# A change to a kernel

A Trainium2 kernel in Tile for eight cores. Each change is traced through the code before it is run; then its result is given, and at the end why.

## The inputs

From the reference program:

~~~python
kernel_name = 'mk_xattn_seq_d2_seqx_r2_f21963'
~~~

The reference program's inputs, by name, type and shape, before any split over the cores:

~~~text
x: bfloat16 [4, 1024, 512]
ctx_1024: bfloat16 [4, 1024, 512]
L0_xattn_Wq: bfloat16 [512, 512]
L0_xattn_bq: bfloat16 [512]
L0_xattn_Wk: bfloat16 [512, 512]
L0_xattn_bk: bfloat16 [512]
L0_xattn_Wv: bfloat16 [512, 512]
L0_xattn_bv: bfloat16 [512]
L0_xattn_Wo: bfloat16 [512, 512]
L0_xattn_bo: bfloat16 [512]
L0_xattn_gamma: bfloat16 [512]
L0_xattn_beta: bfloat16 [512]
L1_xattn_gamma: bfloat16 [512]
L1_xattn_beta: bfloat16 [512]
~~~

## The kernel

This version passes the check below.

~~~python
from concourse import bass, mybir
from concourse.masks import make_identity
from concourse.replica_groups import get_cc_xor_peer_info
BF = mybir.dt.bfloat16
FH = mybir.dt.float16
F32 = mybir.dt.float32
AF = mybir.ActivationFunctionType
ALU = mybir.AluOpType
ET = mybir.EngineType
SCALE = 1.0 / (32.0 ** 0.5)
def input_shard_spec():
    tok = (("core_a", "core_b"), "hbm", None)
    return {"x": tok, "ctx_1024": tok}
def kernel(tc, ins, outs):
    nc = tc.nc
    out = outs[0].rearrange("b s d -> (b s) d")
    out_r = out.rearrange("(r t p) d -> p r t d", r=8, p=128)
    x_in = ins["x"].rearrange("o (t p) d -> p (o t) d", p=128)
    c_in = ins["ctx_1024"].rearrange("o (t p) d -> p (o t) d", p=128)
    W = {k: ins["L0_xattn_W" + k].rearrange("(t p) d -> p t d", p=128) for k in "qkvo"}
    with (
        tc.sbuf_pool(name="cst", bufs=1) as cst,
        tc.sbuf_pool(name="pp", bufs=12) as pp,
        tc.sbuf_pool(name="yp", bufs=4) as yp,
        tc.sbuf_pool(name="pq", bufs=4) as pq,
        tc.sbuf_pool(name="wk", bufs=2) as wk,
        tc.psum_pool(name="ps_s", bufs=3) as ps_s,
        tc.psum_pool(name="ps_o", bufs=1) as ps_o,
        tc.psum_pool(name="ps_m", bufs=1) as ps_m,
    ):
        def c(shape, dt, name):
            return cst.tile(shape, dt, name=name)
        xn = c([128, 4, 512], BF, "xn")
        cn = c([128, 4, 512], BF, "cn")
        wn = {k: c([128, 4, 512], BF, "wn" + k) for k in "qkvo"}
        wT = {k: c([128, 4, 512], BF, "wT" + k) for k in "qkvo"}
        xT = c([128, 4, 512], BF, "xT")
        cT = c([128, 4, 512], BF, "cT")
        QT = [c([128, 512], FH, f"QT{i}") for i in range(4)]
        KA = [c([128, 512], FH, f"KA{i}") for i in range(4)]
        KB = [c([128, 512], FH, f"KB{i}") for i in range(4)]
        V0 = c([128, 4 * 528 + 16], BF, "V0")
        V1 = c([128, 4 * 528 + 16], BF, "V1")
        KV0 = c([128, 4, 512], BF, "KV0")
        KV1 = c([128, 2, 512], BF, "KV1")
        KV2 = c([128, 2, 512], BF, "KV2")
        ks0 = c([128, 512], F32, "ks0")
        ks1 = c([128, 512], F32, "ks1")
        bqk = c([8, 128], BF, "bqk")
        bT = c([128, 8], F32, "bT")
        rows = {n: c([128, 512], BF, "r_" + n) for n in ("bv", "bo", "g0", "b0", "g1", "b1")}
        xb = c([128, 4, 512], F32, "xb")
        ident = c([128, 128], BF, "ident")
        idh = c([128, 128], FH, "idh")
        ones = c([128, 128], BF, "ones")
        avg = c([128, 128], BF, "avg")
        ek = c([128, 4, 512], F32, "ek")
        khi = c([128, 4, 512], BF, "khi")
        khl = c([128, 2, 512], BF, "khl")
        fin = c([128, 4, 512], BF, "fin")
        gat = [c([128, 7, 512], BF, f"gat{i}") for i in range(4)]
        eps = c([128, 1], F32, "eps")
        mhalf = c([128, 1], F32, "mhalf")
        OT = c([128, 4, 4, 128], FH, "OT")
        coll = tc.collective(replica_groups=[list(range(8))],
                             shared_outs=[k[:] for k in KB] + [V1[:], KV1[:], KV2[:], ks1[:]] + [g[:] for g in gat],
                             sems=11)
        with coll as cc, tc.manual_schedule(engines={ET.PE, ET.Activation, ET.DVE, ET.Pool, ET.SP}):
            s_k0, s_k, s_v, s_kv, s_k2, s_k3, s_kvb = cc.sems[0:7]
            s_out = cc.sems[7:11]
            sp, ac = nc.sync.dma_start, nc.scalar.dma_start
            sp(out=wn["k"][:, 0:1, :], in_=W["k"][:, 0:1, :])
            ac(out=cn[:, 0:2, :], in_=c_in[:, 0:2, :])
            sp(out=wn["q"][:, 0:1, :], in_=W["q"][:, 0:1, :])
            ac(out=bqk[0:4, :], in_=ins["L0_xattn_bq"].rearrange("(a p) -> a p", p=128))
            ac(out=bqk[4:8, :], in_=ins["L0_xattn_bk"].rearrange("(a p) -> a p", p=128))
            sp(out=xn[:, 0:2, :], in_=x_in[:, 0:2, :])
            sp(out=cn[:, 2:4, :], in_=c_in[:, 2:4, :])
            sp(out=wn["v"][:], in_=W["v"])
            sp(out=xn[:, 2:4, :], in_=x_in[:, 2:4, :])
            sp(out=rows["bv"][:], in_=ins["L0_xattn_bv"][:].partition_broadcast(128))
            sp(out=wn["k"][:, 1:4, :], in_=W["k"][:, 1:4, :])
            sp(out=wn["q"][:, 1:4, :], in_=W["q"][:, 1:4, :])
            sp(out=wn["o"][:], in_=W["o"])
            for n, k in (("bo", "L0_xattn_bo"), ("g0", "L0_xattn_gamma"), ("b0", "L0_xattn_beta"),
                         ("g1", "L1_xattn_gamma"), ("b1", "L1_xattn_beta")):
                sp(out=rows[n][:], in_=ins[k][:].partition_broadcast(128))
            make_identity(nc, ident[:])
            nc.gpsimd.tensor_scalar(out=idh[:], in0=ident[:], scalar1=1.0, scalar2=0.0, op0=ALU.mult, op1=ALU.add)
            nc.gpsimd.memset(ones[:], 1.0)
            nc.gpsimd.memset(avg[:], 1.0 / 128)
            V0v = V0[:, 0:2112].rearrange("p (k h d) -> p k h d", k=4, d=33)
            nc.gpsimd.memset(V0v[:, :, :, 32:33], 1.0)
            nc.gpsimd.memset(V0[:, 2112:2128], 0.0)
            nc.gpsimd.memset(eps[:], 1e-5)
            nc.gpsimd.memset(mhalf[:], -0.5)
            pools = {"s": ps_s, "o": ps_o, "m": ps_m}
            def copy(e, o, i):
                (nc.vector.tensor_copy if e == "v" else nc.scalar.copy)(o, i)
            def trans(dst, src, t0, t1, e, pl="m"):
                n = (t1 - t0) * 128
                p = pools[pl].tile([128, 4, n], BF, name="tr", tag=pl)
                for t in range(t0, t1):
                    for dc in range(4):
                        nc.tensor.transpose(p[:, dc, (t - t0) * 128:(t - t0 + 1) * 128],
                                            src[:, t, dc * 128:(dc + 1) * 128], ident[:])
                copy(e, dst[:, :, t0 * 128:t1 * 128], p[:])
            def projT(dst, w, src, hg, c0, c1, e, pl="m"):
                bcol = hg + (4 if w == "k" else 0)
                p = pools[pl].tile([128, c1 - c0], F32, name="pj", tag=pl)
                for dc in range(4):
                    nc.tensor.matmul(p[:], lhsT=wT[w][:, dc, hg * 128:(hg + 1) * 128],
                                     rhs=src[:, dc, c0:c1], start=dc == 0, stop=dc == 3)
                if e == "v":
                    nc.vector.tensor_scalar(out=dst[hg][:, c0:c1], in0=p[:], scalar1=bT[:, bcol:bcol + 1],
                                            scalar2=None, op0=ALU.add)
                else:
                    nc.scalar.activation(out=dst[hg][:, c0:c1], in_=p[:], func=AF.Identity,
                                         bias=bT[:, bcol:bcol + 1], scale=1.0)
            def projV(kt, pl):
                p = pools[pl].tile([128, 512], F32, name="pv", tag=pl)
                for dc in range(4):
                    nc.tensor.matmul(p[:], lhsT=cT[:, dc, kt * 128:(kt + 1) * 128], rhs=wT["v"][:, dc, :],
                                     start=dc == 0, stop=dc == 3)
                nc.vector.tensor_tensor(out=V0v[:, kt, :, 0:32], in0=p[:].rearrange("p (h d) -> p h d", d=32),
                                        in1=rows["bv"][:].rearrange("p (h d) -> p h d", d=32), op=ALU.add)
            def pair_send(sem, pairs):
                for arm in tc.SwitchCoreId([ET.Pool], n=256):
                    peer = get_cc_xor_peer_info(arm.logical, 1, node_id_4=arm.node_id_4)
                    for dst, src in pairs:
                        cc.remote_dma(dst, src, remote_sem=sem, pid=peer.peer_pid,
                                      routing_id=peer.peer_routing_id, dma_engine_mask=peer.peer_dma_mask)
                cc.wait_inc(sem, 16 * len(pairs), acquire=[d for d, _ in pairs])
            def kv(dc):
                p = ps_m.tile([128, 512], F32, name="pkv", tag="m")
                for kt in range(4):
                    nc.tensor.matmul(p[:], lhsT=khi[:, kt, dc * 128:(dc + 1) * 128], rhs=cn[:, kt, :],
                                     start=kt == 0, stop=kt == 3)
                nc.vector.tensor_copy(KV0[:, dc, :], p[:])
            def ksum():
                p = ps_m.tile([128, 512], F32, name="pks", tag="m")
                for i in range(2):
                    nc.tensor.matmul(p[:], lhsT=ones[:], rhs=khl[:, i, :], start=i == 0, stop=i == 1)
                nc.vector.tensor_copy(ks0[:], p[:])
            def kvsend_a():
                pair_send(s_kv, [(KV1[:, 0:2], KV0[:, 0:2])])
            def kvsum_a():
                nc.gpsimd.tensor_tensor(out=KV0[:, 0:2], in0=KV0[:, 0:2], in1=KV1[:, 0:2], op=ALU.add)
            def kvsend_b():
                pair_send(s_kvb, [(KV2[:], KV0[:, 2:4]), (ks1[:], ks0[:])])
            def kvsum_b():
                nc.gpsimd.tensor_tensor(out=ks0[:], in0=ks0[:], in1=ks1[:], op=ALU.add)
                nc.gpsimd.tensor_tensor(out=KV0[:, 2:4], in0=KV0[:, 2:4], in1=KV2[:], op=ALU.add)
            def kphi_e(t0, t1):
                nc.scalar.activation(out=ek[:, t0:t1], in_=cn[:, t0:t1], func=AF.Exp)
            def kphi_r(t0, t1):
                nc.scalar.activation(out=khi[:, t0:t1], in_=cn[:, t0:t1], func=AF.Relu)
            def kphi_b(t):
                g = nc.gpsimd
                nc.vector.scalar_tensor_tensor(out=ek[:, t], in0=ek[:, t], scalar=-1.0, in1=khi[:, t],
                                               op0=ALU.add, op1=ALU.min)
                g.tensor_scalar(out=khi[:, t], in0=ek[:, t], scalar1=1.0, scalar2=0.0, op0=ALU.mult, op1=ALU.add)
                if t:
                    g.tensor_tensor(out=ek[:, 0], in0=ek[:, 0], in1=ek[:, t], op=ALU.add)
            def kphi_c():
                g = nc.gpsimd
                g.tensor_scalar(out=khl[:, 0], in0=ek[:, 0], scalar1=1.0, scalar2=0.0, op0=ALU.mult, op1=ALU.add)
                g.tensor_tensor(out=khl[:, 1], in0=ek[:, 0], in1=khl[:, 0], op=ALU.subtract)
            def xbias():
                for t in range(4):
                    nc.gpsimd.tensor_tensor(out=xb[:, t], in0=xn[:, t], in1=rows["bo"][:], op=ALU.add)
            A, B = 0, 1
            steps = []
            def add(hg, q0, nq, side, kts):
                steps.append((hg, q0, nq, [(side, k) for k in kts]))
            def four(hg, q0):
                for sd in (A, B):
                    add(hg, q0, 256, sd, (0, 1)), add(hg, q0, 256, sd, (2, 3))
            for q0 in (0, 256):
                add(0, q0, 256, A, (0, 1)), add(0, q0, 256, A, (2, 3))
            add(0, 0, 256, B, (0, 1)), add(0, 0, 256, B, (2, 3))
            for hg in (1, 2, 3):
                for sd in (A, B):
                    add(hg, 0, 256, sd, (0, 1)), add(hg, 0, 256, sd, (2, 3))
            for q0 in (256, 384):
                add(0, q0, 128, B, (0, 1, 2, 3))
                for hg in (1, 2, 3):
                    add(hg, q0, 128, A, (0, 1, 2, 3)), add(hg, q0, 128, B, (0, 1, 2, 3))
            NS = len(steps)
            Stile, Ptile = {}, {}
            def emitS(n):
                hg, q0, nq, ks_ = steps[n]
                Stile[n] = [ps_s.tile([128, 2, len(ks_), nq], F32, name="S", tag="s") for _ in range(2)]
                for ki, (side, kt) in enumerate(ks_):
                    K = (KA, KB)[side][hg]
                    for h in range(4):
                        r = h * 32
                        nc.tensor.matmul(Stile[n][h // 2][:, h % 2, ki, :],
                                         lhsT=K[r:r + 32, kt * 128:(kt + 1) * 128],
                                         rhs=QT[hg][r:r + 32, q0:q0 + nq],
                                         start=True, stop=True, tile_position=(r, 0))
            def emitE(n):
                hg, q0, nq, ks_ = steps[n]
                Ptile[n] = []
                for i in range(2):
                    P = (pq if n in (2, 3) else pp).tile([128, 2, len(ks_), nq], BF, name="P")
                    nc.scalar.activation(out=P[:], in_=Stile[n][i][:], func=AF.Exp, scale=SCALE)
                    Ptile[n].append(P)
            Ot = {}
            def emitAV(n, qts, first, last, t0):
                hg, q0, nq, ks_ = steps[n]
                nqt = len(qts)
                if first:
                    Ot[0] = ps_o.tile([128, nqt, 4, 48], F32, name="O", tag="o")
                O = Ot[0]
                st = first
                for h in range(4):
                    for ki, (side, kt) in enumerate(ks_):
                        for i, qt in enumerate(qts):
                            nc.tensor.matmul(O[:, i, h, :],
                                             lhsT=Ptile[n][h // 2][:, h % 2, ki, qt * 128:(qt + 1) * 128],
                                             rhs=(V0, V1)[side][:, (kt * 16 + hg * 4 + h) * 33:(kt * 16 + hg * 4 + h) * 33 + 48],
                                             start=st,
                                             stop=last and ki == len(ks_) - 1, skip_group_check=True)
                            st = False
                if last:
                    rc = wk.tile([128, nqt, 4, 1], F32, name="rc", tag=f"rc{nqt}")
                    On = wk.tile([128, nqt, 4, 32], FH, name="On", tag=f"On{nqt}")
                    nc.vector.reciprocal(rc[:], O[:, :, :, 32:33])
                    nc.vector.tensor_tensor(out=On[:], in0=O[:, :, :, 0:32],
                                            in1=rc[:].broadcast_to([128, nqt, 4, 32]), op=ALU.mult)
                    return (hg, t0, nqt, On)
            def emitOT(a, pl="m"):
                hg, t0, nqt, On = a
                pt = pools[pl].tile([128, nqt, 128], FH, name="pt", tag=pl)
                for qt in range(nqt):
                    nc.tensor.transpose(pt[:, qt, :], On[:, qt].rearrange("p h d -> p (h d)"), idh[:])
                nc.vector.tensor_copy(OT[:, hg, t0:t0 + nqt], pt[:])
            def stats(y, key):
                st = wk.tile([128, 6], F32, name="st")
                mv = wk.tile([128, 2], F32, name="mv")
                rs = wk.tile([128, 1], F32, name="rs")
                nc.vector.bn_stats(st[:], y)
                nc.vector.bn_aggr(mv[:], st[:])
                nc.gpsimd.tensor_tensor(out=rs[:], in0=mv[:, 1:2], in1=eps[:], op=ALU.add)
                nc.gpsimd.tensor_tensor(out=rs[:], in0=rs[:], in1=mhalf[:], op=ALU.pow)
                T[key] = (y, mv, rs)
            def apply(key, o, g, b, pool):
                y, mv, rs = T[key]
                if pool:
                    nb = wk.tile([128, 1], F32, name="nb")
                    nc.gpsimd.tensor_scalar(out=nb[:], in0=mv[:, 0:1], scalar1=rs[:], scalar2=-1.0,
                                            op0=ALU.mult, op1=ALU.mult)
                    nc.gpsimd.tensor_scalar(out=y, in0=y, scalar1=rs[:], scalar2=nb[:], op0=ALU.mult, op1=ALU.add)
                    nc.gpsimd.tensor_tensor(out=y, in0=y, in1=rows[g][:], op=ALU.mult)
                    nc.gpsimd.tensor_tensor(out=o, in0=y, in1=rows[b][:], op=ALU.add)
                else:
                    u = yp.tile([128, 512], F32, name="y", tag="y")
                    nc.vector.scalar_tensor_tensor(out=u[:], in0=y, scalar=mv[:, 0:1], in1=rows[g][:],
                                                   op0=ALU.subtract, op1=ALU.mult)
                    nc.vector.scalar_tensor_tensor(out=o, in0=u[:], scalar=rs[:], in1=rows[b][:],
                                                   op0=ALU.mult, op1=ALU.add)
            T = {}
            def po_mm(p, t, hg, start):
                nc.tensor.matmul(p[:], lhsT=OT[:, hg, t], rhs=wT["o"][:, hg, :], start=start, stop=hg == 3,
                                 skip_group_check=True)
            def po_res(p, t):
                nc.tensor.matmul(p[:], lhsT=avg[:], rhs=rows["bo"][:], start=True, stop=False, skip_group_check=True)
                for dc in range(4):
                    nc.tensor.matmul(p[:, dc * 128:(dc + 1) * 128], lhsT=xT[:, dc, t * 128:(t + 1) * 128],
                                     rhs=ident[:], start=False, stop=False, skip_group_check=True)
            def tA(t):
                p = ps_m.tile([128, 512], F32, name="po", tag="m")
                for hg in range(4):
                    po_mm(p, t, hg, hg == 0)
                y = yp.tile([128, 512], F32, name="y", tag="y")
                nc.vector.tensor_tensor(out=y[:], in0=p[:], in1=xb[:, t], op=ALU.add)
                stats(y[:], (t, 0))
            def tB(t, pool=False):
                T[t] = wk.tile([128, 512], F32, name="x1")
                apply((t, 0), T[t][:], "g0", "b0", pool)
            def tC(t):
                T[t, "e"] = wk.tile([128, 512], F32, name="eq")
                T[t, "r"] = wk.tile([128, 512], F32, name="rl")
                nc.scalar.activation(out=T[t, "e"][:], in_=T[t][:], func=AF.Exp)
                nc.vector.tensor_scalar(out=T[t, "r"][:], in0=T[t][:], scalar1=0.0, scalar2=None, op0=ALU.max)
            def tD(t, last=False):
                eq, rl = T[t, "e"], T[t, "r"]
                qb = T[t, "q"] = wk.tile([128, 512], BF, name="qb")
                if last:
                    nc.vector.scalar_tensor_tensor(out=qb[:], in0=eq[:], scalar=-1.0, in1=rl[:], op0=ALU.add, op1=ALU.min)
                nc.vector.scalar_tensor_tensor(out=eq[:], in0=eq[:], scalar=-1.0, in1=rl[:], op0=ALU.add, op1=ALU.min)
                if not last:
                    nc.gpsimd.tensor_scalar(out=qb[:], in0=eq[:], scalar1=1.0, scalar2=0.0, op0=ALU.mult, op1=ALU.add)
            def tail3(t, pl="m"):
                qb = T[t, "q"]
                px = pools[pl].tile([128, 4, 128], BF, name="px", tag=pl)
                for dc in range(4):
                    nc.tensor.transpose(px[:, dc], qb[:, dc * 128:(dc + 1) * 128], ident[:])
                x1T = wk.tile([128, 4, 128], BF, name="x1T")
                nc.vector.tensor_copy(x1T[:], px[:])
                T[t, "x"] = x1T
            def den(t):
                eq = T[t, "e"]
                z = wk.tile([128, 2], F32, name="z")
                T[t, "z"] = z
                nc.vector.scalar_tensor_tensor(out=eq[:], in0=eq[:], scalar=1.0, in1=ks0[:],
                                               op0=ALU.mult, op1=ALU.mult, accum_out=z[:, 0:1])
                nc.vector.tensor_scalar(out=z[:, 1:2], in0=z[:, 0:1], scalar1=1e-6, scalar2=None, op0=ALU.add)
                nc.vector.reciprocal(z[:, 0:1], z[:, 1:2])
            def pa_mm(t, ol="m"):
                pa = pools[ol].tile([128, 512], F32, name="pa", tag=ol)
                T[t, "p"] = pa
                for dc in range(4):
                    nc.tensor.matmul(pa[:], lhsT=T[t, "x"][:, dc], rhs=KV0[:, dc, :], start=dc == 0, stop=dc == 3)
            def tG(t):
                y2 = yp.tile([128, 512], F32, name="y2", tag="y")
                nc.vector.scalar_tensor_tensor(out=y2[:], in0=T[t, "p"][:], scalar=T[t, "z"][:, 0:1], in1=T[t][:],
                                               op0=ALU.mult, op1=ALU.add)
                stats(y2[:], (t, 1))
            def tH(t, pool):
                apply((t, 1), fin[:, t], "g1", "b1", pool)
            def tail_send(t):
                for arm in tc.SwitchCoreId([ET.Pool, ET.SP], n=256):
                    r = arm.logical % 8
                    if r:
                        peer = get_cc_xor_peer_info(arm.logical, r, node_id_4=arm.node_id_4)
                        cc.remote_dma(gat[t][:, r - 1], fin[:, t], remote_sem=s_out[t], pid=peer.peer_pid,
                                      routing_id=peer.peer_routing_id, dma_engine_mask=peer.peer_dma_mask)
                    else:
                        inc = 0
                        for k in range(1, 8):
                            pr = get_cc_xor_peer_info(arm.logical + k, k, node_id_4=arm.node_id_4)
                            inc += bin(pr.peer_dma_mask).count("1")
                        cc.wait_inc(s_out[t], inc, acquire=[gat[t][:]])
                        nc.sync.dma_start(out=out[t * 128:(t + 1) * 128, :], in_=fin[:, t])
                        nc.sync.dma_start(out=out_r[:, 1:8, t, :], in_=gat[t][:])
            zz = c([128, 512], BF, "zz")
            nc.vector.memset(zz[:], 0.0)
            def warm(k, pl="m"):
                p = pools[pl].tile([128, 512], F32, name="wm", tag=pl)
                for _ in range(k):
                    nc.tensor.matmul(p[:], lhsT=zz[:, 0:128], rhs=zz[:], start=True, stop=True)
            warm(5, "o")
            trans(wT["k"], wn["k"], 0, 1, "v", "m")
            warm(1, "o")
            trans(cT, cn, 0, 2, "v", "s")
            kphi_e(0, 2)
            trans(wT["q"], wn["q"], 0, 1, "a", "o")
            trans(xT, xn, 0, 2, "v", "s")
            pb = ps_m.tile([128, 8], BF, name="pb", tag="m")
            nc.tensor.transpose(pb[:], bqk[:], ident[0:8, 0:8])
            nc.vector.tensor_copy(bT[:], pb[:])
            projT(KA, "k", cT, 0, 0, 256, "v", "s")
            kphi_e(2, 4)
            kphi_r(0, 2)
            projT(QT, "q", xT, 0, 0, 256, "a", "o")
            trans(cT, cn, 2, 4, "v", "s")
            emitS(0)
            kphi_r(2, 4)
            L = lambda f, *a, **k: (lambda: f(*a, **k))
            pend, P3 = [], {}
            def ot(pl="m"):
                for a in pend:
                    emitOT(a, pl)
                pend.clear()
            b2, lo, hi = (0, 1), (0,), (1,)
            order = [(0, [(n, b2) for n in (0, 1, 4, 5)])]
            order += [(0, [(n, b2) for n in range(6 + 4 * i, 10 + 4 * i)]) for i in range(3)]
            for t, qs, base in ((2, lo, 18), (3, hi, 25)):
                order.append((t, [(2, qs), (3, qs), (base, lo)]))
                order += [(t, [(base + 1 + 2 * i, lo), (base + 2 + 2 * i, lo)]) for i in range(3)]
            seq = [(n, qs, i == 0, i == len(g) - 1, t) for t, g in order for i, (n, qs) in enumerate(g)]
            def av():
                r = emitAV(*seq.pop(0))
                if r:
                    pend.append(r)
            def last_po():
                P3[0] = ps_s.tile([128, 512], F32, name="po3", tag="s")
                po_res(P3[0], 3)
                po_mm(P3[0], 3, 0, False)
            def proj(w, hg, pl, c0=0, c1=512):
                if w == "k":
                    return L(projT, KA, "k", cT, hg, c0, c1, "v", pl)
                return L(projT, QT, "q", xT, hg, c0, c1, "v", pl)
            def wtr(w, t0, t1, pl):
                return L(trans, wT[w], wn[w], t0, t1, "v", pl)
            PRE = {
                0: [L(trans, xT, xn, 2, 4, "v", "m"), proj("k", 0, "o", 256, 512),
                    L(pair_send, s_k0, [(KB[0][:], KA[0][:])])],
                1: [proj("q", 0, "m", 256, 512)],
            }
            POST = {
                0: [wtr("v", 0, 2, "o")],
                1: [wtr("v", 2, 4, "o"), wtr("k", 1, 2, "m")],
                2: [L(projV, 0, "o"), wtr("q", 1, 2, "m")],
                3: [proj("k", 1, "o"), L(pair_send, s_k, [(KB[1][:], KA[1][:])]), proj("q", 1, "m", 0, 256)],
                4: [L(projV, 1, "o"), L(projV, 2, "m")],
                5: [L(projV, 3, "o"), L(pair_send, s_v, [(V1[:], V0[:])]), wtr("k", 2, 4, "m")],
                6: [av, proj("k", 2, "m"), av, L(pair_send, s_k2, [(KB[2][:], KA[2][:])])],
                7: [av, wtr("q", 2, 4, "m"), L(xbias)],
                8: [proj("q", 2, "m", 0, 256), av, L(kphi_b, 0)],
                9: [ot, av, av, wtr("o", 0, 2, "m"), L(kphi_b, 1)],
                10: [av, proj("k", 3, "m"), L(pair_send, s_k3, [(KB[3][:], KA[3][:])]), L(kphi_b, 2)],
                11: [av, proj("q", 3, "m", 0, 256), L(kphi_b, 3)],
                12: [ot, av, av, wtr("o", 2, 4, "m"), L(kphi_c)],
                13: [av, L(kv, 0)],
                14: [av, L(kv, 1)],
                15: [ot, av, L(kv, 2), L(kvsend_a)],
                16: [av, L(kv, 3), L(kvsum_a)],
                17: [av, proj("q", 1, "m", 256, 512), L(ksum), L(kvsend_b)],
                18: [av, proj("q", 2, "m", 256, 512), L(kvsum_b)],
                19: [ot, av, av, av, L(tA, 0)],
                20: [ot, av, proj("q", 3, "m", 256, 512), L(tB, 0, True)],
                21: [av, L(tA, 1)],
                22: [ot, av, L(tB, 1, True), L(warm, 1)],
                23: [av, L(tC, 0), L(warm, 2)],
                24: [ot, av, L(tD, 0), L(tC, 1), L(warm, 1)],
                25: [av, L(tail3, 0), L(den, 0), L(tD, 1)],
                26: [ot, av, av, av, L(tA, 2)],
                27: [ot, av, L(pa_mm, 0), L(tG, 0), L(tB, 2), L(den, 1)],
                28: [av, L(tail3, 1), L(tC, 2), L(tH, 0, True), L(tail_send, 0)],
                29: [ot, av, L(pa_mm, 1), L(tD, 2), L(tG, 1)],
                30: [av, L(pa_mm, 2), L(den, 2), L(tH, 1, True), L(tail_send, 1), L(tG, 2)],
                31: [ot, av, L(last_po), L(tH, 2, True)],
                32: [av],
            }
            PRE[30] = [L(tail3, 2)]
            for n in range(NS + 1):
                if n < NS:
                    emitE(n)
                for f_ in PRE.get(n, ()):
                    f_()
                if n + 1 < NS:
                    emitS(n + 1)
                for f_ in POST.get(n, ()):
                    f_()
                if n == 31:
                    for hg in (1, 2):
                        po_mm(P3[0], 3, hg, False)
            ot("s")
            assert not seq
            po_mm(P3[0], 3, 3, False)
            warm(10, "o")
            tail_send(2)
            stats(P3[0][:], (3, 0))
            y, mv, rs = T[3, 0]
            u = yp.tile([128, 512], F32, name="y", tag="y")
            x1 = T[3] = wk.tile([128, 512], F32, name="x1")
            eq = T[3, "e"] = wk.tile([128, 512], F32, name="eq")
            rl = wk.tile([128, 512], F32, name="rl")
            qb = wk.tile([128, 512], BF, name="qb")
            x1T = wk.tile([128, 4, 128], BF, name="x1T")
            H = [slice(0, 256), slice(256, 512)]
            nc.vector.scalar_tensor_tensor(out=u[:], in0=y, scalar=mv[:, 0:1], in1=rows["g0"][:],
                                           op0=ALU.subtract, op1=ALU.mult)
            for h in H:
                nc.vector.scalar_tensor_tensor(out=x1[:, h], in0=u[:, h], scalar=rs[:], in1=rows["b0"][:, h],
                                               op0=ALU.mult, op1=ALU.add)
            for h in H:
                nc.scalar.activation(out=eq[:, h], in_=x1[:, h], func=AF.Exp)
                nc.scalar.activation(out=rl[:, h], in_=x1[:, h], func=AF.Relu)
            for i, h in enumerate(H):
                nc.vector.scalar_tensor_tensor(out=qb[:, h], in0=eq[:, h], scalar=-1.0, in1=rl[:, h],
                                               op0=ALU.add, op1=ALU.min)
                px = pools["sm"[i]].tile([128, 2, 128], BF, name="px", tag="sm"[i])
                for dc in range(2):
                    nc.tensor.transpose(px[:, dc], qb[:, i * 256 + dc * 128:i * 256 + (dc + 1) * 128], ident[:])
                copy("va"[i], x1T[:, 2 * i:2 * i + 2], px[:])
            nc.vector.scalar_tensor_tensor(out=eq[:], in0=eq[:], scalar=-1.0, in1=rl[:], op0=ALU.add, op1=ALU.min)
            den(3)
            y2 = yp.tile([128, 512], F32, name="y2", tag="y")
            st2 = wk.tile([128, 2, 6], F32, name="st2")
            pas = [pools["so"[i]].tile([128, 256], F32, name="pa", tag="so"[i]) for i in range(2)]
            for i, h in enumerate(H):
                for dc in range(4):
                    nc.tensor.matmul(pas[i][:], lhsT=x1T[:, dc], rhs=KV0[:, dc, h], start=dc == 0, stop=dc == 3)
                nc.vector.scalar_tensor_tensor(out=y2[:, h], in0=pas[i][:], scalar=T[3, "z"][:, 0:1], in1=x1[:, h],
                                               op0=ALU.mult, op1=ALU.add)
                nc.vector.bn_stats(st2[:, i], y2[:, h])
            mv = wk.tile([128, 2], F32, name="mv")
            rs = wk.tile([128, 1], F32, name="rs")
            nc.vector.bn_aggr(mv[:], st2[:])
            nc.gpsimd.tensor_tensor(out=rs[:], in0=mv[:, 1:2], in1=eps[:], op=ALU.add)
            nc.gpsimd.tensor_tensor(out=rs[:], in0=rs[:], in1=mhalf[:], op=ALU.pow)
            T[3, 1] = (y2[:], mv, rs)
            tH(3, False)
            tail_send(3)
~~~

## The check

Each version is built for the chip and then run in the instruction-level simulator with its race detector on. The run must end, and the outputs must be finite and agree with the reference within bounds. A version can fail by a data race, a semaphore race, a deadlock, NaN or inf, wrong values, a read of memory that it has not written, or a refusal by the build. The simulator fills memory that was never written with NaN and refuses most reads of bytes that still belong to an earlier tile. Tile gives a tile its slot at its first write; tiles of one tag take their slots in the order in which the code first writes them, while other ready work may be reordered; a deadlock over slots is found when the kernel is built.

## Change 1, to the kernel above

~~~diff
--- before.py
+++ after.py
@@ -4,10 +4,14 @@
 BF = mybir.dt.bfloat16
 FH = mybir.dt.float16
 F32 = mybir.dt.float32
+I32 = mybir.dt.int32
+U8 = mybir.dt.uint8
 AF = mybir.ActivationFunctionType
 ALU = mybir.AluOpType
 ET = mybir.EngineType
 SCALE = 1.0 / (32.0 ** 0.5)
+Q2MAX, K2MAX = 256.0, 450.0
+E_ = 2.718281828459045
 def input_shard_spec():
     tok = (("core_a", "core_b"), "hbm", None)
     return {"x": tok, "ctx_1024": tok}
@@ -61,13 +65,22 @@
         gat = [c([128, 7, 512], BF, f"gat{i}") for i in range(4)]
         eps = c([128, 1], F32, "eps")
         mhalf = c([128, 1], F32, "mhalf")
+        blk = c([128, 4], BF, "blk")
+        econ = c([128, 1], F32, "econ")
+        cnt = c([128, 8], BF, "cnt")
+        cnt1 = c([128, 4], BF, "cnt1")
+        tot = c([128, 1], F32, "tot")
+        flag = c([128, 1], I32, "flag")
+        msk = c([128, 512], U8, "msk")
+        OSL = c([128, 4, 2, 128], FH, "OSL")
         OT = c([128, 4, 4, 128], FH, "OT")
         coll = tc.collective(replica_groups=[list(range(8))],
-                             shared_outs=[k[:] for k in KB] + [V1[:], KV1[:], KV2[:], ks1[:]] + [g[:] for g in gat],
-                             sems=11)
+                             shared_outs=[k[:] for k in KB] + [V1[:], KV1[:], KV2[:], ks1[:]] + [g[:] for g in gat] + [cnt1[:]],
+                             sems=12)
         with coll as cc, tc.manual_schedule(engines={ET.PE, ET.Activation, ET.DVE, ET.Pool, ET.SP}):
             s_k0, s_k, s_v, s_kv, s_k2, s_k3, s_kvb = cc.sems[0:7]
             s_out = cc.sems[7:11]
+            s_c = cc.sems[11]
             sp, ac = nc.sync.dma_start, nc.scalar.dma_start
             sp(out=wn["k"][:, 0:1, :], in_=W["k"][:, 0:1, :])
             ac(out=cn[:, 0:2, :], in_=c_in[:, 0:2, :])
@@ -94,6 +107,12 @@
             nc.gpsimd.memset(V0[:, 2112:2128], 0.0)
             nc.gpsimd.memset(eps[:], 1e-5)
             nc.gpsimd.memset(mhalf[:], -0.5)
+            nc.gpsimd.memset(econ[:], E_)
+            nc.gpsimd.memset(blk[:], 0.0)
+            for j in range(4):
+                nc.gpsimd.memset(blk[32 * j:32 * j + 32, j:j + 1], 1.0)
+            nc.gpsimd.memset(msk[:], 0)
+            nc.gpsimd.memset(OSL[:], 0.0)
             pools = {"s": ps_s, "o": ps_o, "m": ps_m}
             def copy(e, o, i):
                 (nc.vector.tensor_copy if e == "v" else nc.scalar.copy)(o, i)
@@ -236,6 +255,80 @@
                 for qt in range(nqt):
                     nc.tensor.transpose(pt[:, qt, :], On[:, qt].rearrange("p h d -> p (h d)"), idh[:])
                 nc.vector.tensor_copy(OT[:, hg, t0:t0 + nqt], pt[:])
+            def sq(src, key):
+                SQ[key] = wk.tile([128, 512], BF, name="sq", tag="qb")
+                nc.gpsimd.tensor_tensor(out=SQ[key][:], in0=src[:], in1=src[:], op=ALU.mult)
+            def count(key, col, lim):
+                p = ps_m.tile([128, 4, 4], F32, name="nr", tag="m")
+                for t in range(4):
+                    nc.tensor.matmul(p[:, t], lhsT=SQ[key][:, t * 128:(t + 1) * 128], rhs=blk[:],
+                                     start=t == 0, stop=t == 3, skip_group_check=True)
+                j = wk.tile([128, 16], BF, name="junk")
+                nc.vector.scalar_tensor_tensor(out=j[:], in0=p[:].rearrange("p a b -> p (a b)"), scalar=lim,
+                                               in1=ones[:, 0:16], op0=ALU.is_le, op1=ALU.mult,
+                                               accum_out=cnt[:, col:col + 1])
+            def csend():
+                pair_send(s_c, [(cnt1[:], cnt[:, 0:4])])
+            def decide():
+                p = ps_m.tile([128, 12], F32, name="nt", tag="m")
+                nc.tensor.matmul(p[:, 0:8], lhsT=ones[:], rhs=cnt[:], start=True, stop=False, skip_group_check=True)
+                nc.tensor.matmul(p[:, 8:12], lhsT=ones[:], rhs=cnt1[:], start=False, stop=True, skip_group_check=True)
+                nc.vector.reduce_sum(tot[:], p[:], axis=mybir.AxisListType.X)
+                nc.vector.tensor_scalar(out=flag[:], in0=tot[:], scalar1=12 * 2048 - 0.5, scalar2=None, op0=ALU.is_lt)
+            def slow_unit(t, hg):
+                O = ps_o.tile([128, 1, 4, 48], F32, name="O", tag="o")
+                for h in range(4):
+                    r = h * 32
+                    mx = wk.tile([128, 3], F32, name="mx")
+                    def s_mm(side):
+                        S = ps_m.tile([128, 512], F32, name="Ss", tag="m")
+                        nc.tensor.matmul(S[:], lhsT=QT[hg][r:r + 32, t * 128:(t + 1) * 128],
+                                         rhs=(KA, KB)[side][hg][r:r + 32, :], start=True, stop=True,
+                                         tile_position=(r, 0))
+                        return S
+                    for side in (0, 1):
+                        S = s_mm(side)
+                        nc.vector.reduce_max(mx[:, side:side + 1], S[:], axis=mybir.AxisListType.X)
+                    nc.vector.tensor_scalar(out=mx[:, 2:3], in0=mx[:, 0:1], scalar1=mx[:, 1:2], scalar2=-1.0,
+                                            op0=ALU.max, op1=ALU.mult)
+                    for side in (0, 1):
+                        S = s_mm(side)
+                        u = wk.tile([128, 512], F32, name="eq")
+                        P = wk.tile([128, 512], BF, name="qb")
+                        PT = wk.tile([128, 4, 128], BF, name="x1T")
+                        nc.vector.tensor_scalar(out=u[:], in0=S[:], scalar1=mx[:, 2:3], scalar2=SCALE,
+                                                op0=ALU.add, op1=ALU.mult)
+                        nc.gpsimd.tensor_tensor(out=P[:], in0=econ[:].broadcast_to([128, 512]), in1=u[:], op=ALU.pow)
+                        pt = ps_m.tile([128, 4, 128], BF, name="px", tag="m")
+                        for kt in range(4):
+                            nc.tensor.transpose(pt[:, kt], P[:, kt * 128:(kt + 1) * 128], ident[:])
+                        nc.vector.tensor_copy(PT[:], pt[:])
+                        for kt in range(4):
+                            v = (kt * 16 + hg * 4 + h) * 33
+                            nc.tensor.matmul(O[:, 0, h, :], lhsT=PT[:, kt], rhs=(V0, V1)[side][:, v:v + 48],
+                                             start=h == 0 and side == 0 and kt == 0, stop=side == 1 and kt == 3,
+                                             skip_group_check=True)
+                rc = wk.tile([128, 1, 4, 1], F32, name="rc", tag="rc1")
+                On = wk.tile([128, 1, 4, 32], FH, name="On", tag="On1")
+                nc.vector.reciprocal(rc[:], O[:, :, :, 32:33])
+                nc.vector.tensor_tensor(out=On[:], in0=O[:, :, :, 0:32],
+                                        in1=rc[:].broadcast_to([128, 1, 4, 32]), op=ALU.mult)
+                pt = ps_m.tile([128, 128], FH, name="pt", tag="m")
+                nc.tensor.transpose(pt[:], On[:].rearrange("p a h d -> p (a h d)"), idh[:])
+                nc.vector.tensor_copy(OT[:, hg, t] if t < 2 else OSL[:, hg, t - 2], pt[:])
+            def guard():
+                idx = {e: nc.engines[e].value_load(flag[0:1, 0:1], min_val=0, max_val=1)
+                       for e in (ET.PE, ET.DVE, ET.Pool)}
+                for arm in tc.Switch(idx, 2, hint="guard"):
+                    if arm:
+                        nc.vector.memset(msk[:], 1)
+                        for t in range(4):
+                            for hg in range(4):
+                                slow_unit(t, hg)
+            def merge(t, a, b):
+                nc.vector.copy_predicated(OT[:, a:b, t], msk[:, 0:(b - a) * 128].rearrange("p (a b) -> p a b", b=128),
+                                          OSL[:, a:b, t - 2])
+            SQ = {}
             def stats(y, key):
                 st = wk.tile([128, 6], F32, name="st")
                 mv = wk.tile([128, 2], F32, name="mv")
@@ -378,6 +471,7 @@
             def last_po():
                 P3[0] = ps_s.tile([128, 512], F32, name="po3", tag="s")
                 po_res(P3[0], 3)
+                merge(3, 0, 3)
                 po_mm(P3[0], 3, 0, False)
             def proj(w, hg, pl, c0=0, c1=512):
                 if w == "k":
@@ -393,31 +487,32 @@
             POST = {
                 0: [wtr("v", 0, 2, "o")],
                 1: [wtr("v", 2, 4, "o"), wtr("k", 1, 2, "m")],
-                2: [L(projV, 0, "o"), wtr("q", 1, 2, "m")],
+                2: [L(projV, 0, "o"), wtr("q", 1, 2, "m"), L(sq, KA[0], "k0")],
                 3: [proj("k", 1, "o"), L(pair_send, s_k, [(KB[1][:], KA[1][:])]), proj("q", 1, "m", 0, 256)],
-                4: [L(projV, 1, "o"), L(projV, 2, "m")],
+                4: [L(projV, 1, "o"), L(projV, 2, "m"), L(sq, KA[1], "k1")],
                 5: [L(projV, 3, "o"), L(pair_send, s_v, [(V1[:], V0[:])]), wtr("k", 2, 4, "m")],
-                6: [av, proj("k", 2, "m"), av, L(pair_send, s_k2, [(KB[2][:], KA[2][:])])],
-                7: [av, wtr("q", 2, 4, "m"), L(xbias)],
-                8: [proj("q", 2, "m", 0, 256), av, L(kphi_b, 0)],
+                6: [av, proj("k", 2, "m"), av, L(count, "k0", 0, K2MAX), L(sq, QT[0], "q0"),
+                    L(pair_send, s_k2, [(KB[2][:], KA[2][:])])],
+                7: [av, wtr("q", 2, 4, "m"), L(count, "k1", 1, K2MAX), L(sq, KA[2], "k2")],
+                8: [proj("q", 2, "m", 0, 256), av, L(kphi_b, 0), L(count, "q0", 4, Q2MAX)],
                 9: [ot, av, av, wtr("o", 0, 2, "m"), L(kphi_b, 1)],
                 10: [av, proj("k", 3, "m"), L(pair_send, s_k3, [(KB[3][:], KA[3][:])]), L(kphi_b, 2)],
-                11: [av, proj("q", 3, "m", 0, 256), L(kphi_b, 3)],
-                12: [ot, av, av, wtr("o", 2, 4, "m"), L(kphi_c)],
-                13: [av, L(kv, 0)],
-                14: [av, L(kv, 1)],
-                15: [ot, av, L(kv, 2), L(kvsend_a)],
-                16: [av, L(kv, 3), L(kvsum_a)],
-                17: [av, proj("q", 1, "m", 256, 512), L(ksum), L(kvsend_b)],
-                18: [av, proj("q", 2, "m", 256, 512), L(kvsum_b)],
-                19: [ot, av, av, av, L(tA, 0)],
-                20: [ot, av, proj("q", 3, "m", 256, 512), L(tB, 0, True)],
-                21: [av, L(tA, 1)],
-                22: [ot, av, L(tB, 1, True), L(warm, 1)],
+                11: [av, proj("q", 3, "m", 0, 256), L(count, "k2", 2, K2MAX), L(sq, KA[3], "k3"), L(kphi_b, 3)],
+                12: [ot, av, av, wtr("o", 2, 4, "m")],
+                13: [av, proj("q", 1, "m", 256, 512), L(sq, QT[1], "q1"), L(count, "k3", 3, K2MAX)],
+                14: [av, proj("q", 2, "m", 256, 512), L(csend), L(sq, QT[2], "q2"), L(count, "q1", 5, Q2MAX)],
+                15: [ot, av, proj("q", 3, "m", 256, 512), L(sq, QT[3], "q3"), L(kphi_c), L(count, "q2", 6, Q2MAX)],
+                16: [av, L(kv, 0), L(count, "q3", 7, Q2MAX)],
+                17: [av, L(kv, 1), L(kvsend_a), L(xbias)],
+                18: [av, L(kv, 2), L(decide)],
+                19: [ot, L(guard), av, av, av, L(tA, 0)],
+                20: [ot, av, L(kv, 3), L(ksum), L(kvsend_b), L(tB, 0, True)],
+                21: [av, L(tA, 1), L(kvsum_a)],
+                22: [ot, av, L(tB, 1, True), L(kvsum_b)],
                 23: [av, L(tC, 0), L(warm, 2)],
                 24: [ot, av, L(tD, 0), L(tC, 1), L(warm, 1)],
                 25: [av, L(tail3, 0), L(den, 0), L(tD, 1)],
-                26: [ot, av, av, av, L(tA, 2)],
+                26: [ot, av, av, av, L(merge, 2, 0, 4), L(tA, 2)],
                 27: [ot, av, L(pa_mm, 0), L(tG, 0), L(tB, 2), L(den, 1)],
                 28: [av, L(tail3, 1), L(tC, 2), L(tH, 0, True), L(tail_send, 0)],
                 29: [ot, av, L(pa_mm, 1), L(tD, 2), L(tG, 1)],
@@ -440,6 +535,7 @@
                         po_mm(P3[0], 3, hg, False)
             ot("s")
             assert not seq
+            merge(3, 3, 4)
             po_mm(P3[0], 3, 3, False)
             warm(10, "o")
             tail_send(2)
~~~

### Trace

1. Hunks in order.
- Header: dtypes I32 and U8; constants Q2MAX, K2MAX, E_.
- `cst`: `blk`, `econ`, `cnt`, `cnt1`, `tot`, `flag`, `msk`, `OSL`. `cnt1[:]` joins `shared_outs`; `sems` goes 11 to 12, with `s_c = cc.sems[11]`.
- Pool memsets of `econ`, `blk`, `msk`, `OSL`.
- New helpers: `sq` (wk tag "qb"), `count` and `decide` (PSUM tag "m"), `csend`, `slow_unit` (tags "o", "m", "eq", "qb", "x1T", "rc1", "On1", "mx"), `guard`, `merge`.
- `last_po` gains `merge(3, 0, 3)`.
- POST rows 2 to 22 and 26 are reordered. `xbias`, `kphi_c`, `kv`, `ksum`, the sends and the sums move later; the late `proj("q", ...)` calls move earlier; one `warm` goes.
- The tail gains `merge(3, 3, 4)`.

2. Space, in bytes per partition, tiles rounded to 32.
- `cst` before: xn, cn, wn, wT, xT, cT 49152; QT, KA, KB 12288; V0, V1 8512; KV0, KV1, KV2 8192; ks0, ks1 4096; bqk, bT 288; rows 6144; xb 8192; four small matrices 1024; ek 8192; khi 4096; khl 2048; fin 4096; gat 28672; eps, mhalf 64; OT 4096; zz 1024. Sum 150176.
- pp 24576, pq 8192, yp 8192.
- wk, one buffer: rc 64, On 768, st/mv/rs/nb 128, x1/eq/rl 6144, qb and x1T 2048, z 32, st2 64 = 9248; twice that is 18496. Old total 209632.
- Growth: OSL 2048, msk 512, six small tiles 192, junk and mx 2 × 64 = 128, so 2880. New total 212512.
- The Trainium skill (SBUF) gives about 208 KiB usable. It fits with about 300 to spare, provided nothing unseen is allocated.

3. PSUM. No pool or tag is added. The largest new tile, `Ss`, is 2048 bytes, one bank. 3 + 1 + 1 slots stand.

4. Does `sq` read complete operands? KA[0]'s second half is written in PRE 0 and QT[0]'s in PRE 1. KA[1] is written at POST 3 (sq at 4), KA[2] at 6 (sq at 7), KA[3] at 10 (sq at 11). QT[1] columns 0:256 come at 3 and 256:512 at 13, just before its `sq`; QT[2] at 8 and 14; QT[3] at 11 and 15. All operands are SBUF, so Pool may read them.

5. Does tag "qb" with two slots lock up? First writes go k0, k1, q0, k2, k3, q1, q2, q3. q0 needs k0's count, which stands before it in row 6; k2 needs k1's, before it in row 7; k3 needs q0's (row 8); q1 needs k2's (11); q2 needs k3's (13); q3 needs q1's (14). Every release precedes the reuse in code order. The later `qb` of `tD` follows counts q2 (15) and q3 (16). No cycle.

6. `count`: `lhsT=SQ[key][:, t * 128:(t + 1) * 128], rhs=blk[:]` gives [128, 4]. `blk` is zeroed, then set in four quadrants at starts 0, 32, 64, 96 by the same engine on each core's own partitions. Only t = 0 has start; on the other columns its clear left the bits off, so they overwrite, as the Trainium skill (PSUM) states. The DVE operation has one PSUM tensor (`p`) and `ones` from SBUF. `accum_out` lands in bf16 `cnt`; counts up to 16 are exact. Could a low-precision check refuse that output? The passing code accumulates into F32 `z`, so it does not settle the point, and no printed line states the check. It stays a risk.

7. `csend` sits at row 14; the last of columns 0..3 is written by `count("k3", 3, ...)` in row 13. Columns 4 to 7 are other bytes, so count q1 in row 14 does not touch the source. `cc.wait_inc(sem, 16 * 1, acquire=[cnt1])` uses a semaphore of its own, used once. Both cores of a pair reach it in the same Pool order, after s_k3 at 10 and before s_kv at 17. PE waits on Pool for `SQ`, and Pool waits on the peer's sends, which need only earlier projections; the order is acyclic.

8. `decide`: all eight columns exist by row 16. `p[:, 0:8]` has start and `p[:, 8:12]` has none; its bits were just cleared, so it overwrites. The total over 12 columns is 12 × 128 × 16 = 24576 = 12 × 2048; the threshold is 24575.5. If all norms are within limits, flag is 0. The value is exact in fp32.

9. `guard` at row 19 loads `flag` on PE, DVE and Pool. Are any other engines used in the arm? `slow_unit` issues matmuls and transposes, DVE operations, and Pool `pow`; no `nc.scalar`, no DMA. `flag` is written at 18, before the loads. The implementation of `value_load` and `tc.Switch` is not printed.

10. Is the single "o" slot held across the guard? `av` calls: 6 (2), 7, 8 end group one; 9 (2), 10, 11 group two; 12 (2), 13, 14 group three; 15 to 18 group four. So at 19 sixteen items are done, `ot` drains hg 3, and the next `first` comes after guard. `O` is free. "m" is free too: each S is consumed before the next S or px. In the arm, `start` occurs once for each `O`, at h = 0, side 0, kt 0, and the other columns overwrite first. Both outcomes of the flag are therefore computed validly.

11. In the arm, t = 0, 1 overwrites `OT` after all four hg were stored (`ot` precedes `guard`) and before `tA(0)`. t = 2, 3 goes to OSL indices 0, 1, which `merge` reads as `t - 2`. Without the arm OSL is zero and `msk` is zero, both from Pool memsets, so no unwritten read.

12. Are the `merge` destinations written? For t = 2: avs at 19 (3), 20–21, 22–23, 24–25; hg 3 drains at 26's `ot`, before `merge(2, 0, 4)`. For t = 3: 26 (3), 27–28, 29–30, so hg 0..2 have drained by 31's `ot`, before `last_po`; hg 3 comes at `ot("s")`, before `merge(3, 3, 4)`. Shapes are [128, b-a, 128] on destination, mask and data; all in SBUF from partition 0. Mask is U8, data FH; the Trainium skill names CopyPredicated but gives no dtype limit for the mask.

13. Moved linear-attention work. khi is finished by kphi_b(3) at 11; kv(0), kv(1) at 16, 17, then kvsend_a; kvsum_a at 21. kv(2) 18, kv(3) and ksum 20 (khl from 15), kvsend_b 20, kvsum_b 22. First readers: den(0) at 25, pa_mm(0) at 27. `xbias` at 17 precedes tA(0) at 19. QT[1] columns 256 onward, at 13, precede emitS(19) in trip 18. Closed. The dropped `warm` feeds no reader.

14. Weighing. No order, slot, initialization or value fault was found. The open risks are refusals: about 300 bytes of margin, a bf16 `accum_out`, and the runtime switch. Riskiest new access is `copy_predicated` over OT; it is closed by the Pool memsets of `msk` and `OSL` and by the `ot` before each merge. The forecast is a pass.

Verdict before the run: it passes the check (chance of passing: 73 in 100).

### Result

The version passed the check.

## Why change 1 passed

A near version deadlocked:

~~~text
concourse.bass_interp.DeadlockException: Deadlock detected!
Tile On_3226 (needed by I-3054, BassTileSwitchBlock from kernel.py::322) is waiting for a slot of tag 'On1' of pool 'wk' (bufs=2); only 1 of that tag's slots is held (by On_3024), but this control-flow block can't start until as many are free as its body uses.
If the tiles on a line above must be live at the same time, raise bufs= for their tag or give some of them another tag.
Core 0, ins I-5873, InstMatmult from kernel.py::358 deadlocked waiting for instruction I-3231, InstTensorCopy from kernel.py::318 to complete in instruction I-5873
[cut]
~~~

From that version to this one:

~~~diff
--- before.py
+++ after.py
@@ -506,5 +506,5 @@
                 17: [av, L(kv, 1), L(kvsend_a), L(xbias)],
                 18: [av, L(kv, 2), L(decide)],
-                19: [ot, av, av, av, L(guard), L(tA, 0)],
+                19: [ot, L(guard), av, av, av, L(tA, 0)],
                 20: [ot, av, L(kv, 3), L(ksum), L(kvsend_b), L(tB, 0, True)],
                 21: [av, L(tA, 1), L(kvsum_a)],
~~~

The tightest place is `guard` against the `wk` slots of tag `On1`. Each `slow_unit` first-writes an `On` with `tag="On1"`. The arm holds 16 of them, and the pool has `bufs=2`. The near version's message states the rule: a control-flow block cannot start until as many slots of a tag are free as its body uses. One slot, held by `On_3024`, is therefore enough to stop it.

The near row was `[ot, av, av, av, L(guard), L(tA, 0)]`. Its three `av` calls take steps 2, 3 and 18, the whole first group of t = 2 with one query tile. The last call creates an `On` of tag `On1`, which goes into `pend`. Its reader, `emitOT`, runs in row 20's `ot`, after `guard`. The block waits for the slot, and the read that would free it stands behind the block. The message does not name the call, but `On_3024` must be this tile: no other `On1` tile is written before the block, and tiles of one tag are first written in code order.

The passing row, `19: [ot, L(guard), av, av, av, L(tA, 0)]`, drains `pend` first. The earlier groups used nqt = 2, hence tag `On2`, so no `On1` exists before `guard`. The other body tags are free as well: `O` has been read, the q2 and q3 squares were counted in rows 15 and 16, and the first `eq` and `x1T` come in rows 23 and 25.

The trace in hindsight. Step 10 decided it, in part. It found that `ot` precedes `guard` and that the next group follows, but applied this to "o" and "m", never to `On1` or the block rule.

Step 6 is false: "on each core's own partitions". For j = 1, 2, 3 cores are counted from the start, so cores 0 and 1 write 32–63, 64–95, 96–127, which the full memset gave to cores 2–7. Whether a wait separates them is not printed; on a chip, not run.

Step 7 is false: "Pool waits on the peer's sends, which need only earlier projections". `csend`'s `cc.wait_inc` holds no engine; `decide`'s matmul waits for `cnt1`. `csend` also needs the counts.

Step 14 ranks `copy_predicated` as the riskiest new access and lists no slot among its open risks; the tightest place was the `On1` slot.

The pass settles space, bf16 `accum_out`, mask dtype and the switch build.

To carry over. When a runtime switch whose body allocates pool tiles is placed in a software-pipelined schedule, list for each tag in its body the tiles still awaiting a reader at that point, and check that no such reader is issued after the block, unless as many other slots of that tag are free as the body uses.
